# A change to a kernel

A Trainium2 kernel in raw Bass. Each change is traced through the code before it is run; then its result is given, and at the end why.

## The inputs

From the reference program:

~~~python
kernel_name = 'mk_decoder_postln_d1_seqx_r8_5a9664'
~~~

The reference program's inputs, by name, type and shape:

~~~text
x: float32 [64, 64, 128]
ctx_1024: float32 [64, 64, 128]
L0_attn_mask: bool [4, 256]
L0_attn_W_qk: float32 [128, 1024]
L0_attn_W_v: float32 [128, 128]
L0_attn_W_out: float32 [128, 128]
L0_attn_b_out: float32 [128]
L0_attn_conv: float32 [8, 21]
L0_xattn_w_igate: float32 [4, 384]
L0_xattn_b_igate: float32 [4]
L0_xattn_w_fgate: float32 [4, 384]
L0_xattn_b_fgate: float32 [4]
L0_xattn_ln_weight: float32 [128]
L0_ffn_shared_up: float32 [1, 128, 512]
L0_ffn_shared_down: float32 [1, 512, 128]
L0_ffn_routed_up: float32 [8, 128, 512]
L0_ffn_routed_down: float32 [8, 512, 128]
L0_ffn_router_w: float32 [128, 8]
~~~

## The kernel

This version passes the check below. Parts that the changes do not touch are left out, as marked.

~~~python
import concourse.bass as bass
from concourse import mybir
from contextlib import ExitStack
F32 = mybir.dt.float32
F32R = mybir.dt.float32r
BF16 = mybir.dt.bfloat16
I32 = mybir.dt.int32
ALU = mybir.AluOpType
ACT = mybir.ActivationFunctionType
AX = mybir.AxisListType
P = 128
B, S, D = 64, 64, 128
NT = B * S // P
GT = 4
NG = NT // GT
W = GT * P
H, DQ = 8, 64
DV = D // H
MAXPOS = 10
NH, DH = 4, 32
FF, E = 512, 8
# ... lines 22 to 31 stand in the diff
ROW = D + 2
GATE, DEST = D, D + 1
DUMP = 9
REG = B * S + P
NR = NG // 2
# ... lines 37 to 43 stand in the diff
    def __call__(self, ins):
        self.n += 1
        ins.then_inc(self.sem, 1)
        self.eng.wait_ge(self.sem, self.base + self.n)
    def start(self, base):
        self.base, self.n = base, 0
def pause(eng, sem, value, passed):
    eng.wait_ge(sem, value)
    eng.sem_inc(passed, 1)
def spread(ap, shape):
    return ap.unsqueeze(len(shape) - 1).broadcast_to(shape)
def decoder_layer(nc, x, ctx_in, w_qk, w_v, w_out, b_out, conv, w_ig, b_ig, w_fg, b_fg, ln_w,
                  sh_up, sh_down, ro_up, ro_down, router_w, out):
    es = ExitStack()
    def sb(name, shape, dt=F32):
        return es.enter_context(nc.sbuf_tensor(name, shape, dt))
    def sem(name):
        return es.enter_context(nc.semaphore(name))
    pair = es.enter_context(nc.psum_tensor("pair", [P, 2, 512], F32))
    bank = [pair[:, n, :] for n in range(2)]
# ... lines 64 to 66 left out
    out_tok = out.rearrange("(t a) s d -> (a s) t d", a=2)
    conv_pad = nc.dram_tensor("conv_pad", (H, P), F32, kind="Internal").ap()
    slots = nc.dram_tensor("slots", (E * REG + FILL_TILES * P, ROW), F32, kind="Internal").ap()
    routed = nc.dram_tensor("routed", (2 * B * S + DUMP * P, D), F32, kind="Internal").ap()
    tkr = sb("tkr", [P, NT, ROW])
    tok = tkr[:, :, 0:D]
    x2T = sb("x2T", [P, NT * P])
    total_in = sb("total_in", [P, NT, D])
    wup = sb("wup", [P, E * FF])
# ... lines 76 to 78 left out
    ident = sb("ident", [P, P])
# ... lines 80 to 94 left out
    HR = P // GT
# ... lines 96 to 105 left out
    prob = sb("prob", [P, GT, H * S])
# ... lines 107 to 111 left out
    vblk = sb("vblk", [P, GT * 8, 2, DV + 1])
# ... lines 113 to 116 left out
    stats = sb("stats", [P, GT, 6])
# ... lines 118 to 156 left out
    mvf = sb("mvf", [P, NT, 2])
# ... lines 158 to 164 left out
    hotb = sb("hotb", [P, RT, E], BF16)
    psum_e = sb("psum_e", [P, RT])
    p2nd = sb("p2nd", [P, RT])
# ... lines 168 to 191 stand in the diff
    toffi = sb("toffi", [1, ENTRIES], I32)
    prefill = x2T[:, 0:DUMP * ROW].rearrange("p (b r) -> p b r", r=ROW)
    shT = [qblk[a][:, :, :, :].rearrange("p n h s -> p (n h s)").rearrange("p (c w) -> p c w", w=W) for a in range(2)]
    NX = 2 * NP
    xr = [zbuf[:, n * ROW:(n + 1) * ROW] for n in range(NX)]
    yr = [rh[0][:, :, :, :].rearrange("p a h s -> p (a h s)")[:, n * D:(n + 1) * D] for n in range(4)]
    xrT = cT[0][:, 0:2 * P].rearrange("p (a d) -> p a d", a=2)
    wst = [a[:, :, :].rearrange("p a b -> p (a b)") for a in (decay, cmat)]
    wst_hi, wst_lo = ([w[:, 4 * q:4 * q + 4, :].rearrange("p a b -> p (a b)") for q in range(2)] for w in (wq_hi, wq_lo))
    xp_hi, xp_lo = ([w[1][:, q * 2 * P:(q + 1) * 2 * P] for q in range(2)] for w in (xT_hi, xT_lo))
    x2_hi, x2_lo = ([w[:, 4 * n:4 * n + 4, :].rearrange("p a b -> p (a b)") for n in range(2)] for w in (wq_hi, wq_lo))
    sup_hi, sup_lo = xT_hi[0], xT_lo[0]
# ... lines 204 to 209 stand in the diff
    res_ok stat_ok mv_ok lnv_ok rstd_ok x1_ok asteps cs_ok x1T_ps x1T_ok cT_ps cT_ok g_ps
    vc_ps nrm_ok nsq_ok fabs_ok fexp_ok flog_ok igsteps rh_ok mrow_ok emx_ok floor_ok qblk_ok
    vals_ok vald_ok dd_ps decay_ok c_ok u_ps h_ok hsq_ok hva_ok hn_ok hln_ok hrs_ok res1_ok mv1_ok
# ... lines 213 to 234 stand in the diff
        return bank[5 if r < NR - 2 else 6][:, 264:264 + (RT + 1) * E]
    def up_bank(q, b):
        return bank[2 + 2 * q + b]
# ... lines 238 to 243 left out
    def _(sp):
# ... lines 245 to 261 left out
        sp.dma_start(conv_pad, cpad[:, :]).then_inc(s["stored"], 16)
        sp.wait_ge(s["stored"], 16)
        sp.dma_start(hankel, bass.AP(tensor=conv_pad.tensor, offset=0, ap=[[1, S], [P, H], [1, S]])).then_inc(s["ld_hank"], 16)
# ... lines 265 to 267 left out
        for n in range(FILL_TILES // DUMP):
            rows = slice(E * REG + n * DUMP * P, E * REG + (n + 1) * DUMP * P)
            if n > 0:
                sp.wait_ge(s["pr_ps"], 2 * n)
            sp.dma_start(slots[rows, :].rearrange("(b p) r -> p b r", p=P), prefill[:, :, :]).then_inc(s["st_out"], 16)
# ... lines 273 to 284 left out
        def second_copy(g):
# ... lines 286 to 289 left out
            sp.dma_start(tk1[:, r, 0:D], tok[:, r, :]).then_inc(s["tk_ok"], 16)
# ... lines 291 to 301 left out
        sp.dma_start(wup[:, :].rearrange("p (e f) -> p e f", e=E), ro_up.rearrange("e h f -> h e f")).then_inc(s["ld_wup"], 16)
# ... lines 303 to 308 left out
        def load_pair(p, m):
            row = sp.value_load(toffi[0:1, bass.ds(p, 1)], min_val=0, max_val=E * REG - 2 * P)
            both = zbuf[:, 2 * m * ROW:(2 * m + 2) * ROW].rearrange("p (a r) -> p a r", a=2)
            sp.dma_start(both, slots[bass.ds(row, 2 * P), :].rearrange("(a p) r -> p a r", p=P)).then_inc(ld_xr[m], 16)
        def pair_again(i, m):
            for n in (2 * m, 2 * m + 1):
                sp.wait_ge(sc_y[n % 4], 16 * (4 * i - 3 + n // 4))
            load_pair(i * NP + m, m)
# ... lines 317 to 320 left out
        def load_alone(t):
            n = t % NX
            sp.wait_ge(sc_y[n % 4], 16 * ((t - NX) // 4 + 1))
            row = sp.value_load(toffi[0:1, t - MATES:t - MATES + 1], min_val=0, max_val=E * REG + (SLOT_TILES - 1) * P)
            sp.dma_start(xr[n][:, :], slots[bass.ds(row, P), :]).then_inc(ld_xr[n // 2], 16)
        sp.wait_ge(s["toff_ok"], 1)
# ... lines 327 to 331 left out
        for e in range(E):
            row = sp.value_load(padi[0:1, e:e + 1], min_val=0, max_val=E * REG - P)
            sp.dma_start(slots[bass.ds(row, P), :], slots[E * REG + e * P:E * REG + e * P + P, :]).then_inc(s["stored"], 16)
        sp.wait_ge(s["toff_ok"], 2)
        sp.wait_ge(scat[NR - 2], 16 * 2 * RT)
# ... lines 337 to 362 stand in the diff
        st = Steps(pool, s["const_p"])
        def x_lo(g, q):
            pool.wait_ge(s["xhi_ok"], g + 1)
            if not isinstance(g, int) or g >= 2:
                pool.wait_ge(s["z_ps"], H * (g - 1))
            pool.wait_ge(s["xT_ok"], g + 1)
            pool.tensor_tensor(xT_lo[q][:, :], xTp[q][:, :], xT_hi[q][:, :], ALU.subtract).then_inc(s["xlo_ok"], 1)
# ... lines 370 to 376 left out
        st(pool.affine_select(out=ident[:, :], in_=ident[:, :], compare_op=ALU.not_equal, fill=1.0,
                              base=0, pattern=[[-1, P]], channel_multiplier=1))
        st(pool.memset(flip[:, :], 0.0))
        st(pool.affine_select(out=flip[:, :].rearrange("p (a s) -> p a s", a=2), in_=flip[:, :].rearrange("p (a s) -> p a s", a=2),
                              compare_op=ALU.not_equal, fill=1.0, base=1 - S, pattern=[[0, 2], [1, S]], channel_multiplier=1))
        st(pool.memset(trib[:, :], 1.0))
        st(pool.affine_select(out=trib[:, :], in_=trib[:, :], compare_op=ALU.is_gt, fill=0.0, base=0,
                              pattern=[[1, P]], channel_multiplier=-1))
# ... lines 385 to 393 left out
        st(pool.iota(io_full[:, :], [[2 * P, NT // 2]], base=2 * P - 1, channel_multiplier=0, allow_small_or_imprecise_dtypes=True))
        st(pool.iota(io_tau[:, :], [[1, ALONE]], base=0, channel_multiplier=0, allow_small_or_imprecise_dtypes=True))
        st(pool.iota(cum[:, 0, :], [[REG, E]], base=0, channel_multiplier=0, allow_small_or_imprecise_dtypes=True))
        st(pool.iota(tkr[:, :, :].bitcast(I32)[:, :, DEST], [[1, NT]], base=0, channel_multiplier=NT))
        bias_in(0)
        x_lo(1, 1)
        bias_in(1)
# ... lines 401 to 406 stand in the diff
            for n in range(2):
                x_lo(2 * i + n, n)
                bias_in(2 * i + n)
        mst = Steps(pool, s["mask_ok"])
        key = ident[:, :].rearrange("p (i r) -> p i r", i=GT)[:, :, HR // 2:HR]
        tiles = [P, 2 * GT, GT, HR // 2]
# ... lines 413 to 428 left out
        def weighted(g):
# ... lines 430 to 432 left out
            pool.tensor_tensor(hlw[:, :, :].rearrange("p (k h) d -> p k (h d)", k=GT),
                               hst[g % 2][:, :, :].rearrange("p (k h) d -> p k (h d)", k=GT),
                               lnw[:, :].unsqueeze(1).broadcast_to([P, GT, D]), ALU.mult).then_inc(s["hlw_ok"], 1)
        def rows_of(g):
# ... lines 437 to 440 left out
            for h in range(NH // 2, NH):
                pool.tensor_scalar(rh[g % 2][:, :, h, :], amax[:, :].rearrange("p (a s) -> p a s", a=2),
                                   row[:, NH + h:NH + h + 1], row[:, h:h + 1], ALU.mult, ALU.add).then_inc(s["rh_ok"], 1)
        def scatter(n):
# ... lines 445 to 449 left out
            pool.indirect_dma_start(slots, bass.IndirectOffsetOnAxis(ap=slot[:, k, t:t + 1], axis=0),
                                    (tkr, tk1)[k][:, t, :], None).then_inc(scat[g // 2], 16)
# ... lines 452 to 526 left out
        first = IN_B
# ... lines 528 to 559 left out
    def _(act):
# ... lines 561 to 621 left out
        def group_a(g, q, more, turn=True, first=False, front=False):
# ... lines 623 to 687 left out
        group_a(0, 0, True, first=True)
# ... lines 689 to 733 left out
        def group_b(g):
            now, before, last = 0 <= g < NG, 0 <= g - 1 < NG, 0 <= g - 2 < NG
            after, second = 0 <= g + 1 < NG, 0 <= g + 2 < NG
# ... lines 737 to 791 left out
        act.activation(sup_hi[:, :], sup[:, :], ACT.Copy).then_inc(s["xhi_ok"], 1)
# ... lines 793 to 819 left out
        def gelu(t, n):
            act.wait_ge(s["up_ps"], t + 1)
            act.activation(hT[:, n % 2, :], bank[2 + n % 2][:, :], ACT.Gelu).then_inc(s["hT_ok"], 1)
        def w_high(p, q):
            e = act.value_load(texpi[0:1, bass.ds(p, 1)], min_val=0, max_val=E - 1)
            if not (isinstance(p, int) and p < 2):
                act.wait_ge(s["up_ps"], 2 * p - 2)
            act.activation(wst_hi[q], wup[:, bass.ds(e * FF, FF)], ACT.Copy).then_inc(s["wq_ok"], 1)
        def rows_high(p, q):
            act.wait_ge(s["xr_ps"], 2 * p + 2)
            act.activation(xp_hi[q], bank[q][:, 0:2 * P], ACT.Copy).then_inc(s["xhi_ok"], 1)
        def gelu_pair(p, q):
            for b in range(2):
                act.wait_ge(s["up_ps"], 2 * p + b + 1)
                act.activation(prob[:, 2 * q + b, :], up_bank(q, b)[:, :], ACT.Gelu).then_inc(s["hT_ok"], 1)
        def pair_step(p, q, more=True):
            rows_high(p, q)
            gelu_pair(p - 1, 1 - q)
            if more:
                w_high(p + 1, 1 - q)
        act.wait_ge(s["ld_wup"], 16)
        act.wait_ge(s["toff_ok"], 3)
        w_high(0, 0)
        rows_high(0, 0)
# ... lines 844 to 874 stand in the diff
        def warm(n):
            for _ in range(n):
                mm(bank[4][:, 0:P], ident[:, :], ident[:, :], start=True, stop=True)
        def filler(b, n):
            for _ in range(n):
                mm(bank[b][:, 0:P], ident[:, :], ident[:, :], start=True, stop=True)
# ... lines 881 to 892 left out
        def z_mm(g, h):
# ... lines 894 to 900 left out
            mm(bank[4 + h % 2][:, :], wq_hi[:, h, :], xl[:, :], start=False, stop=True).then_inc(s["z_ps"], 1)
        def proj(g, k):
            pe.wait_ge(s["oT_ok"], GT * g + k + 1)
            mm(bank[2 + k % 2][:, 264:264 + D], oT[:, :], wo[:, :], start=True, stop=True).then_inc(s["pr_ps"], 1)
        def out_turn(g, k):
            pe.wait_ge(s["o_ok"], GT * g + k + 1)
            pe.transpose(bank[2 + k % 2][:, 136:136 + P], o[:, :], ident[:, :]).then_inc(s["oT_ps"], 1)
# ... lines 908 to 947 left out
        def group_a(g):
            more, first, last = g + 1 < NG, g == 0, g == NG - 1
# ... lines 950 to 1125 left out
        def ranks(r):
# ... lines 1127 to 1132 left out
            to = places(r)
            mm(to, one_row[:, :], cum[:, r, :].unsqueeze(1).broadcast_to([1, RT + 1, E]), start=True, stop=False,
               skip_group_check=True)
            mm(to[:, 0:RT * E], trib[:, :], hotb[:, :, :].rearrange("p t e -> p (t e)"), start=False, stop=False,
               skip_group_check=True)
# ... lines 1138 to 1151 left out
        def group_b(g):
            now, last = 0 <= g < NG, 0 <= g - 2 < NG
            after, second = 0 <= g + 1 < NG, 0 <= g + 2 < NG
# ... lines 1155 to 1192 left out
            if g == NG - 1:
                pe.wait_ge(s["c_ok"], NT - 1)
# ... lines 1195 to 1199 left out
        pe.wait_ge(s["res_ok"], NT + GT)
        for g in range(NG):
            group_b(g)
        def sh_down_mm(g):
            pe.wait_ge(s["sh_ok"], FC * g + FC)
            if g >= 2:
                pe.wait_ge(s["base_ok"], g - 1)
# ... lines 1207 to 1211 left out
        pe.wait_ge(s["c_ok"], NT)
# ... lines 1213 to 1230 left out
        def expert(t):
            return pe.value_load(texpi[0:1, bass.ds(t, 1)], min_val=0, max_val=E - 1)
        def loads(t):
            m = t % NX // 2
            return len(range(m, MATES, NP)) + len([u for u in range(2 * MATES, min(t + 2, SLOT_TILES)) if u % NX // 2 == m])
        def turn(t):
            if t % 2 == 0:
                pe.wait_ge(ld_xr[t % NX // 2], 16 * loads(t))
# ... lines 1239 to 1248 stand in the diff
            m.then_inc(s["up_ps"], 1)
        def down(t, n):
            e = expert(t - MATES)
            pe.wait_ge(s["hT_ok"], t + 1)
            if not (isinstance(t, int) and t < 2):
                pe.wait_ge(s["y_ok"], t - 1)
# ... lines 1255 to 1258 left out
        def turn_pair(p, m, i):
            pe.wait_ge(ld_xr[m], 16 * (i + 1))
            for a in range(2):
                if a == 0 and not (isinstance(p, int) and p < 2):
                    pe.wait_ge(s["xrT_ok"], 2 * p - 2)
                pe.transpose(bank[m % 2][:, a * P:(a + 1) * P], xr[2 * m + a][:, 0:D], ident[:, :]).then_inc(s["xr_ps"], 1)
        def up_pair(p, q):
            pe.wait_ge(s["wst_ok"], 2 * p + 2)
            pe.wait_ge(s["xrT_ok"], 2 * p + 2)
            for c in range(FC):
                b, k = c // 2, slice(c * P, (c + 1) * P)
                if c % 2 == 0 and not (isinstance(p, int) and p < 2):
                    pe.wait_ge(s["hT_ok"], 2 * p - 3 + b)
# ... lines 1272 to 1275 left out
                if c % 2 == 1:
                    m.then_inc(s["up_ps"], 1)
        def down_pair(p, q):
            e = expert(p)
            pe.wait_ge(s["hT_ok"], 2 * p + 2)
            for a in range(2):
                if not (isinstance(p, int) and p == 0):
                    pe.wait_ge(s["y_ok"], 2 * p + a - 1)
                for c in range(FC):
                    m = mm(bank[6 + a][:, 0:D], hTp[:, q, c // 2, c % 2, a, :],
                           wdn[:, bass.ds(e * (FC * D) + c * D, D)], start=(c == 0), stop=(c == FC - 1))
                m.then_inc(s["y_ps"], 1)
        def pair_step(p, m, i):
            if not (isinstance(p, int) and p < 2):
                turn_pair(p, m, i)
            if not (isinstance(p, int) and p < 1):
                up_pair(p - 1, (m - 1) % 2)
# ... lines 1293 to 1310 stand in the diff
        pe.wait_ge(s["sh_ok"], FC * (NG - 1) + 2)
        turn_pair(0, 0, 0)
        turn_pair(1, 1, 0)
        sh_down_mm(NG - 1)
        pe.wait_ge(s["ld_wdn"], 16)
        for p in range(NP):
            pair_step(p, p, 0)
        pe.wait_ge(s["toff_ok"], 3)
# ... lines 1319 to 1325 stand in the diff
        up_pair(MATES - 1, (MATES - 1) % 2)
        down_pair(MATES - 2, (MATES - 2) % 2)
        turn(first + 1)
        up(first, first)
        down_pair(MATES - 1, (MATES - 1) % 2)
        for t in range(first + 2, SLOT_TILES):
            turn(t)
            up(t - 1, t - 1)
            down(t - 2, t - 2)
# ... lines 1335 to 1343 stand in the diff
        tt, tsc, stt = dve.tensor_tensor, dve.tensor_scalar, dve.scalar_tensor_tensor
        dve.sem_inc(s["res_ok"], GT)
        dve.sem_inc(s["pT_ok"], 1)
        st = Steps(dve, s["vsteps"])
        dve.wait_ge(s["ld_conv"], 16)
        lo = S - 1 - MAXPOS
        nn = 2 * MAXPOS + 1
        dve.tensor_copy(cpad[:, lo:lo + nn], cin[:, :]).then_inc(s["cpad_ok"], 1)
        dve.tensor_copy(cpad[:, 0:lo], cin[:, 0:1].broadcast_to([H, lo])).then_inc(s["cpad_ok"], 1)
        dve.tensor_copy(cpad[:, lo + nn:P], cin[:, nn - 1:nn].broadcast_to([H, P - lo - nn])).then_inc(s["cpad_ok"], 1)
# ... lines 1354 to 1360 left out
        tt(xT_lo[0][:, :], bank[7][:, :], xT_hi[0][:, :], ALU.subtract).then_inc(s["xlo_ok"], 1)
        for w in range(2):
            for e in range(2):
                dve.wait_ge(s["wq_ok"], 2 * w + e + 1)
                stt(wq_cut[1][:, w, :, e, :], wqk_cut[:, w, :, e, :], DQ ** -0.5 if w == 0 else 1.0, wq_cut[0][:, w, :, e, :],
                    ALU.mult, ALU.subtract).then_inc(s["wqlo_ok"], 1)
# ... lines 1367 to 1391 left out
        def layernorm(g, mv_sem, rstd_sem, src, dst, done):
            dve.wait_ge(rstd_sem, g + 1)
            for k in range(GT):
                tsc(dst[:, k, :], src[:, k, :], mv[:, k, 0:1], rstd[:, k:k + 1],
                    ALU.subtract, ALU.mult).then_inc(done, 1)
# ... lines 1397 to 1448 left out
                dve.tensor_copy(al[0][r, k, :, :].rearrange("p a s -> p (a s)"), arow[r, :]).then_inc(s["keys_ok"], 1)
        def group_a(g, first=False, last=False):
# ... lines 1451 to 1474 left out
        group_a(0, first=True)
# ... lines 1476 to 1507 left out
        def variance(g):
# ... lines 1509 to 1511 left out
            stt(hva[:, :], hva[:, :], 1.0 / DH, nsq[:, :], ALU.mult, ALU.add).then_inc(s["hva_ok"], 1)
        def residual_b(g):
            dve.wait_ge(s["hrs_ok"], g + 1)
            dve.wait_ge(s["hlw_ok"], g + 1)
            tt(hlw[:, :, :], hlw[:, :, :], spread(hrs[:, :], [P, GT * NH, DH]), ALU.mult).then_inc(s["hn_ok"], 1)
            dve.wait_ge(s["hn_ok"], g + 1)
            h3 = hlw[:, :, :].rearrange("p (k h) d -> p k (h d)", k=GT)
            tt(res[:, :, :], h3, tok[:, g4(g * GT), :], ALU.add).then_inc(s["res1_ok"], 1)
            dve.wait_ge(s["res1_ok"], g + 1)
        def moments_b(g):
# ... lines 1522 to 1525 left out
            for k in range(GT):
                dve.bn_aggr(mv[:, k, :], stats[:, k, :]).then_inc(s["mv1_ok"], 1)
# ... lines 1528 to 1532 left out
        def route_logits(b):
            dve.wait_ge(s["lg_ok"], 2 * b + 2)
            r(dve.tensor_reduce(m8[:, :], lg[:, :, :], AX.X, ALU.max))
            tt(lg[:, :, :], lg[:, :, :], spread(m8[:, :], full), ALU.subtract).then_inc(s["lmax_ok"], 1)
# ... lines 1537 to 1551 left out
        def route_hot(b):
            r(tt(hot[:, 1, :, :], cand[:, :, :], spread(m8[:, :], full), ALU.is_equal))
            tt(hotb[:, :, :], hot[:, 0, :, :], hot[:, 1, :, :], ALU.add).then_inc(s["hotb_ok"], 1)
        def route_gates(b):
            c = slice(b * RT, b * RT + RT)
            r(dve.reciprocal(tkr[:, c, GATE], psum_e[:, :]))
            r(tt(tk1[:, c, GATE], p2nd[:, :], tkr[:, c, GATE], ALU.mult))
        def route_slots(b):
            dve.wait_ge(s["rank_ps"], b + 1)
            at = places(b)
            dve.tensor_copy(cum[:, b + 1, :], at[0:1, RT * E:(RT + 1) * E]).then_inc(s["cum_ok"], 1)
# ... lines 1563 to 1621 stand in the diff
            stt(total_in[:, r, :], tok[:, r, :], 2.0, bank[4 + g % 2][:, :].rearrange("p (k d) -> p k d", k=GT),
                ALU.mult, ALU.add).then_inc(s["base_ok"], 1)
        def head_sums(g):
            dve.wait_ge(s["cs_ok"], 16 * (g + 1))
            c3 = cs[g % 2][:, :, :].rearrange("p k (h d) -> p (k h) d", h=NH)
            bst(dve.tensor_reduce(vsum[:, :], c3, AX.X, ALU.add))
        def values_d(g):
            c3 = cs[g % 2][:, :, :].rearrange("p k (h d) -> p (k h) d", h=NH)
            stt(vals[g % 2][:, :, :, :].rearrange("p k h d -> p (k h) d")[:, :, 0:DH], spread(vsum[:, :], [P, GT * NH, DH]),
                -1.0 / DH, c3, ALU.mult, ALU.add).then_inc(s["vald_ok"], 1)
# ... lines 1632 to 1732 left out
        def x_out(t, n):
            dve.wait_ge(s["xr_ps"], t + 1)
            dve.tensor_copy(xrT[:, n % 2, :], bank[n % 2][:, 0:P]).then_inc(s["xrT_ok"], 1)
        def w_out(t, n):
            e = dve.value_load(texpi[0:1, bass.ds(t - MATES, 1)], min_val=0, max_val=E - 1)
            if t >= 2 * MATES + 2:
                pause(dve, s["up_ps"], t - 1, s["passed_dve"])
            dve.tensor_copy(wst[n % 2], wup[:, bass.ds(e * FF, FF)]).then_inc(s["wst_ok"], 1)
        def y_out(t, n, times):
            dve.wait_ge(s["y_ps"], t + 1)
            if not (isinstance(t, int) and t < 4):
                dve.wait_ge(sc_y[n % 4], 16 * times)
            tsc(yr[n % 4][:, :], bank[6 + n % 2][:, 0:D], xr[n % NX][:, GATE:GATE + 1], None,
                ALU.mult).then_inc(s["y_ok"], 1)
        def w_low(p, q):
            e = dve.value_load(texpi[0:1, bass.ds(p, 1)], min_val=0, max_val=E - 1)
            pause(dve, s["wq_ok"], 5 + p, s["passed_dve"])
            tt(wst_lo[q], wup[:, bass.ds(e * FF, FF)], wst_hi[q], ALU.subtract).then_inc(s["wst_ok"], 2)
        def rows_low(p, q):
            dve.wait_ge(s["xhi_ok"], 2 * NG + 2 + p)
            tt(xp_lo[q], bank[q][:, 0:2 * P], xp_hi[q], ALU.subtract).then_inc(s["xrT_ok"], 2)
        def pair_step(p, m, i):
            known = isinstance(p, int)
            rows_low(p, m % 2)
            if not known or p >= 2:
                t, n = 2 * p - 4, 2 * m - 4
                y_out(t, n, t // 4 if known else 4 * i + n // 4)
            if not known or p >= 1 and p + 1 < MATES:
                w_low(p + 1, (m + 1) % 2)
            if known and p + 1 == MATES:
                w_out(2 * MATES, 0)
            if not known or p >= 2:
                y_out(t + 1, n + 1, (t + 1) // 4 if known else 4 * i + (n + 1) // 4)
        dve.wait_ge(s["ld_wup"], 16)
        w_low(0, 0)
        rows_low(0, 0)
        w_low(1, 1)
# ... lines 1770 to 1779 stand in the diff
        w_out(first + 1, first + 1)
        y_out(first - 3, first - 3, (first - 3) // 4)
# ... lines 1782 to 1825 stand in the diff
        'L0_ffn_shared_up', 'L0_ffn_shared_down', 'L0_ffn_routed_up', 'L0_ffn_routed_down', 'L0_ffn_router_w']
def kernel(**inputs):
# ... lines 1828 to 1841 left out
~~~

## The check

Each version is built for the chip and then run in the instruction-level simulator with its race detector on. The run must end, and the outputs must be finite and agree with the reference within bounds. A version can fail by a data race, a semaphore race, a deadlock, NaN or inf, wrong values, a read of memory that it has not written, or a refusal by the build. The simulator fills memory that was never written with NaN and refuses most reads of bytes that still belong to an earlier tile.

## Change 1, to the kernel above

~~~diff
--- before.py
+++ after.py
@@ -22,10 +22,14 @@
 FC = FF // P
 FILL_TILES = 2 * NT + E
 SLOT_TILES = FILL_TILES - 1
-PAIRS = (8, 16, 25)
+PAIRS = (8, 16, 24)
 MATES = PAIRS[-1]
 ALONE = SLOT_TILES - 2 * MATES
 ENTRIES = MATES + ALONE
+EARLY = 3 * NT // 4
+EG = EARLY // GT
+FIRST_LATE = 2 * MATES + E
+BY_ACT = FIRST_LATE + 2
 NP = 8
 IN_B = 21
 IN_LOOP = IN_B + 32
@@ -37,7 +41,7 @@
 RT = 2 * GT
 BIG = 1e30
 LN_EPS = 1e-5
-N_CONST, N_TABLES, N_MASK = 16, 23, 17
+N_CONST, N_TABLES, N_MASK = 16, 26, 17
 class Steps:
     def __init__(self, eng, sem):
         self.eng, self.sem, self.base, self.n = eng, sem, 0, 0
@@ -168,24 +172,31 @@
     io_e = sb("io_e", [P, E])
     io_128 = sb("io_128", [1, NT])
     io_full = sb("io_full", [1, NT // 2])
+    io_even = sb("io_even", [1, NT // 2])
+    regs = sb("regs", [1, 2 * E])
     io_tau = sb("io_tau", [1, ALONE])
     io_reg = sb("io_reg", [1, E])
     cum = sb("cum", [1, NR + 1, E])
     one_row = sb("one_row", [1, P])
     sel = sb("sel", [P, 2, RT, E])
     slot = sb("slot", [P, 2, NT], I32)
-    one8 = sb("one8", [1, E])
+    one8 = sb("one8", [1, 2 * E])
     cnt = sb("cnt", [1, E])
     padi = sb("padi", [1, E], I32)
     gt = sb("gt", [1, E, NT])
     ntile = sb("ntile", [1, E])
-    ctile = sb("ctile", [1, E])
-    skip = sb("skip", [1, E])
-    capf = sb("capf", [1, E + 1])
+    ctile = sb("ctile", [1, 2 * E])
+    skip = sb("skip", [1, 2 * E])
+    capf = sb("capf", [1, 2 * E + 1])
     used = sb("used", [1, E + 1])
     more = sb("more", [1, E])
+    begin = sb("begin", [1, 2 * E + 1])
+    left = sb("left", [1, 2 * E])
+    step = sb("step", [1, 2 * E])
     tau0 = sb("tau0", [1, ALONE])
-    tcmp = sb("tcmp", [1, ALONE, E])
+    free = vblk[0:1, :, :, :].rearrange("p t a d -> p (t a d)")
+    tcmp = free[:, 0:ALONE * 2 * E].rearrange("p (n w) -> p n w", n=ALONE)
+    tlate = sb("tlate", [1, ALONE])
     texp = sb("texp", [1, ALONE])
     texpi = sb("texpi", [1, ENTRIES], I32)
     toff = sb("toff", [1, ALONE])
@@ -204,6 +215,7 @@
     hT = prob[:, 2:4, :]
     hTp = prob[:, :, :].rearrange("p (q b) (c a d) -> p q b c a d", q=2, c=2, a=2)
     y0, y1, fin = (a[:, :].rearrange("p (t d) -> p t d", d=D) for a in (wup, wdn, x2T))
+    y0e = tkr[:, :, :].rearrange("p t r -> p (t r)")[:, 0:EARLY * D].rearrange("p (t d) -> p t d", d=D)
     names = """ld_tok ld_tok1 ld_wqk ld_conv ld_hank bias_ok qzero_ok ld_attn ld_small ld_gw ld_wup ld_wdn ld_sh cpad_ok
     const_p const_v wq_ok read_ok prep_ps gw_ok vsteps xT_ps xT_ok xhi_ok xlo_ok
     wqlo_ok z_ps z_ok s_ps v_ps v_ok logit_ok exp_ok pT_ps pT_ok av_ps o_ok oT_ps oT_ok pr_ps
@@ -213,22 +225,25 @@
     rstd1_ok x2_ok bsteps x2T_ps lg_ps lg_ok lmax_ok lexp_ok tokb_ok lnd_ok fl_ps hlw_ok
     tk_ok x2e_ok shift_ok rsteps hotb_ok rank_ps cum_ok slot_ok cnt_ok toff_ok iota_ok
     pre_ok mask_ok shu_ps sh_ok shd_ps shk_ps base_ok xr_ps xrT_ok up_ps wst_ok hT_ok y_ps y_ok passed_pool
-    passed_dve keys_ok passed_pe mv2_ok rstd2_ok fina_ok find_ok tot_ps stored st_out""".split()
+    passed_dve keys_ok passed_pe mv2_ok rstd2_ok fina_ok find_ok tot_ps stored st_out early_ok wsa_ok""".split()
     s = {n: sem(n) for n in names}
     ld_xr = [sem(f"ld_xr{n}") for n in range(NP)]
     sc_y = [sem(f"sc_y{n}") for n in range(4)]
-    ld_y = [sem(f"ld_y{n}") for n in range(NG)]
+    ld_y = [sem(f"ld_y{n}") for n in range(EG)]
     scat = [sem(f"scat{n}") for n in range(NR)]
     al_ok = [sem(f"al_ok{k}") for k in range(GT)]
     def g4(t):
         return bass.ds(t, GT)
     SH_BANK = [0, 1, 7, 3]
-    FIN_BANK = [4, 5, 0, 1, 2, 3, 6, 7]
-    A_TILES = [(3, g + 1) for g in range(NG - 3)] + [(4, NG - 2), (0, NG - 2), (4, NG - 1)]
-    D_TILES = [(1, g + 1) for g in range(NG - 3)] + [(0, NG - 3), (4, NG - 2), (0, NG - 2)]
+    FIN_BANK = {EG: 4, EG + 1: 5}
+    A_TILES = [4, 4, 4, 4, 4, 0, 4, 2]
+    def a_done(g):
+        return len([n for n in range(g + 1) if A_TILES[n] > 0])
+    def d_done(g):
+        return len([n for n in range(g + 1) if A_TILES[n] < GT])
     def total(t):
         g, k = t // GT, t % GT
-        return bank[FIN_BANK[g]][:, k * D:(k + 1) * D]
+        return total_in[:, t, :] if g < EG else bank[FIN_BANK[g]][:, k * D:(k + 1) * D]
     def x_bank(g):
         return bank[4 if g == 0 else 0]
     def places(r):
@@ -337,26 +352,38 @@
         pair_loop(PAIRS[0] // NP, PAIRS[1] // NP)
         sp.wait_ge(s["toff_ok"], 3)
         sp.wait_ge(scat[NR - 1], 16 * 2 * RT)
+        sp.wait_ge(s["stored"], 16 * (1 + E))
         pair_loop(PAIRS[1] // NP, MATES // NP)
-        pair_again(MATES // NP, 0)
         sp.wait_ge(s["toff_ok"], 4)
-        sp.wait_ge(s["stored"], 16 * (1 + E))
         for t in range(2 * MATES, SLOT_TILES):
             load_alone(t)
+        def sums_in(g, first, second):
+            r = slice(g * GT, g * GT + GT)
+            for k, y in enumerate((first, second)):
+                sp.dma_start(y[:, r, :], routed[k * B * S:(k + 1) * B * S, :].rearrange("(p t) d -> p t d", t=NT)[:, r, :])\
+                    .then_inc(ld_y[g % EG], 16)
+        def result_out(g):
+            r = slice(g * GT, g * GT + GT)
+            if A_TILES[g] > 0:
+                sp.wait_ge(s["fina_ok"], a_done(g))
+            if A_TILES[g] < GT:
+                sp.wait_ge(s["find_ok"], d_done(g))
+            sp.dma_start(out_tok[:, r, :], fin[:, r, :]).then_inc(s["stored"], 16)
+        for n in range(4):
+            sp.wait_ge(sc_y[n], 16 * len(range(n, FIRST_LATE, 4)))
+        sp.wait_ge(s["base_ok"], NG)
+        for g in range(EG):
+            if g >= 3:
+                sp.wait_ge(ld_y[g - 3], 32)
+            sums_in(g, y0e, fin)
+        for g in range(2):
+            result_out(g)
         for n in range(4):
             sp.wait_ge(sc_y[n], 16 * len(range(n, SLOT_TILES, 4)))
-        for g in range(NG):
-            r = slice(g * GT, g * GT + GT)
-            if g >= 2:
-                sp.wait_ge(ld_y[max(g - 3, 0)], 32)
-            for k, y in enumerate((y0, y1)):
-                sp.dma_start(y[:, r, :], routed[k * B * S:(k + 1) * B * S, :].rearrange("(p t) d -> p t d", t=NT)[:, r, :])\
-                    .then_inc(ld_y[g], 16)
-        for g in range(NG):
-            r = slice(g * GT, g * GT + GT)
-            sp.wait_ge(s["fina_ok"], A_TILES[g][1])
-            sp.wait_ge(s["find_ok"], D_TILES[g][1])
-            sp.dma_start(out_tok[:, r, :], fin[:, r, :]).then_inc(s["stored"], 16)
+        for g in range(EG, NG):
+            sums_in(g, y0, y1)
+        for g in range(2, NG):
+            result_out(g)
         sp.wait_ge(s["stored"], 16 * (1 + E + NG))
     @block.gpsimd
     def _(pool):
@@ -401,6 +428,9 @@
         st(pool.memset(prefill[:, :, :], 0.0))
         pool.iota(prefill[:, :, :].bitcast(I32)[:, :, DEST], [[P, DUMP]], base=2 * B * S,
                   channel_multiplier=1).then_inc(s["pre_ok"], 1)
+        st(pool.iota(io_even[:, :], [[2 * P, NT // 2]], base=P, channel_multiplier=0, allow_small_or_imprecise_dtypes=True))
+        st(pool.memset(regs[:, :], float(REG)))
+        st(pool.memset(regs[:, E - 1:E], float((1 - E) * REG)))
         for q in range(2):
             pool.memset(qblk[q][:, :, :, :], 0.0).then_inc(s["qzero_ok"], 1)
         with pool.Fori(1, NG // 2) as i:
@@ -844,31 +874,38 @@
         w_high(1, 1)
         for p in range(1, NP):
             pair_step(p, p % 2)
-        with act.Fori(1, MATES // NP) as i:
-            for m in range(NP):
-                pair_step(NP * i + m, m % 2)
-        pair_step(MATES - 1, (MATES - 1) % 2, more=False)
+        for p in range(NP, MATES):
+            pair_step(p, p % 2, more=p + 1 < MATES)
         gelu_pair(MATES - 1, (MATES - 1) % 2)
+        def w_copy(t, n):
+            e = act.value_load(texpi[0:1, t - MATES:t - MATES + 1], min_val=0, max_val=E - 1)
+            act.wait_ge(s["up_ps"], t - 1)
+            act.activation(wst[n % 2], wup[:, bass.ds(e * FF, FF)], ACT.Copy).then_inc(s["wsa_ok"], 1)
         for t in range(2 * MATES, SLOT_TILES):
             gelu(t, t % 2)
+            if BY_ACT <= t + 2 < SLOT_TILES:
+                w_copy(t + 2, t)
         act.preload_act_table_set("natural_log_exp_and_others")
-        def last_rstd(g):
-            r = slice(g * GT, g * GT + GT)
-            act.wait_ge(s["mv2_ok"], GT * g + GT)
+        def last_rstd(n, lo, hi):
+            r = slice(lo * GT, hi * GT)
+            act.wait_ge(s["mv2_ok"], GT * hi)
             act.activation(lnf[:, r], mvf[:, r, 1], ACT.Ln, bias=eps[:, 0:1]).then_inc(s["lnv_ok"], 1)
-            act.wait_ge(s["lnv_ok"], 2 * NG + g + 1)
+            act.wait_ge(s["lnv_ok"], 2 * NG + n + 1)
             act.activation(rstdf[:, r], lnf[:, r], ACT.Exp, scale=-0.5).then_inc(s["rstd2_ok"], 1)
-        def last_act(g):
-            act.wait_ge(s["shift_ok"], min(g + 1, NG - 1))
-            for t in range(g * GT, g * GT + A_TILES[g][0]):
+        def last_act(g, shifts):
+            act.wait_ge(s["shift_ok"], shifts)
+            for t in range(g * GT, g * GT + A_TILES[g]):
                 m = act.activation(fin[:, t, :], total(t), ACT.Identity, scale=rstdf[:, t:t + 1], bias=shift[:, t:t + 1])
             m.then_inc(s["fina_ok"], 1)
-        last_rstd(0)
-        for g in range(NG - 2):
-            last_rstd(g + 1)
-            last_act(g)
-        last_rstd(NG - 1)
-        last_act(NG - 1)
+        last_rstd(0, 0, EG - 2)
+        for g in range(EG - 2):
+            last_act(g, 1)
+        last_rstd(1, EG - 2, EG)
+        last_act(EG - 2, 2)
+        last_rstd(2, EG, EG + 1)
+        last_act(EG, 3)
+        last_rstd(3, EG + 1, NG)
+        last_act(NG - 1, 4)
     @block.tensor
     def _(pe):
         mm = pe.matmul
@@ -1239,10 +1276,12 @@
             pe.wait_ge(s["xrT_ok"], max(t - 1, 2 * MATES))
             pe.transpose(bank[t % 2][:, 0:P], xr[t % NX][:, 0:D], ident[:, :]).then_inc(s["xr_ps"], 1)
         def up(t, n):
-            pe.wait_ge(s["wst_ok"], t + 1)
+            if t >= BY_ACT:
+                pe.wait_ge(s["wsa_ok"], t - BY_ACT + 1)
+            else:
+                pe.wait_ge(s["wst_ok"], t + 1)
             pe.wait_ge(s["xrT_ok"], t + 1)
-            if not (isinstance(t, int) and t < 2):
-                pe.wait_ge(s["hT_ok"], t - 1)
+            pe.wait_ge(s["hT_ok"], t - 1)
             for c in range(FC):
                 m = mm(bank[2 + n % 2][:, c * P:(c + 1) * P], wst[n % 2][:, c * P:(c + 1) * P], xrT[:, n % 2, :],
                        start=True, stop=True)
@@ -1293,18 +1332,12 @@
             if not (isinstance(p, int) and p < 2):
                 down_pair(p - 2, m % 2)
         def base_in(g):
-            if g == 0:
-                pe.wait_ge(s["base_ok"], NG)
-            if g == 2:
-                pe.wait_ge(s["xrT_ok"], SLOT_TILES)
-            if g == 4:
-                pe.wait_ge(s["hT_ok"], SLOT_TILES)
-            if g == 6:
-                pe.wait_ge(s["y_ok"], SLOT_TILES)
+            pe.wait_ge(s["base_ok"], NG)
+            pe.wait_ge(s["hT_ok"], 2 * MATES)
             mm(bank[FIN_BANK[g]][:, :], ident[:, :], total_in[:, g * GT:g * GT + GT, :], start=True, stop=False, skip_group_check=True)
         def sums(g):
             r = slice(g * GT, g * GT + GT)
-            pe.wait_ge(ld_y[g], 32)
+            pe.wait_ge(ld_y[g - EG], 64)
             mm(bank[FIN_BANK[g]][:, :], ident[:, :], y0[:, r, :], start=False, stop=False, skip_group_check=True)
             mm(bank[FIN_BANK[g]][:, :], ident[:, :], y1[:, r, :], start=False, stop=True, skip_group_check=True).then_inc(s["tot_ps"], 1)
         pe.wait_ge(s["toff_ok"], 1)
@@ -1319,7 +1352,6 @@
         with pe.Fori(PAIRS[0] // NP, MATES // NP) as i:
             for m in range(NP):
                 pair_step(i * NP + m, m, i)
-        pair_step(MATES - 1, (MATES - 1) % NP, MATES // NP)
         pe.wait_ge(s["toff_ok"], 4)
         first = 2 * MATES
         turn(first)
@@ -1335,9 +1367,9 @@
         up(SLOT_TILES - 1, SLOT_TILES - 1)
         down(SLOT_TILES - 2, SLOT_TILES - 2)
         down(SLOT_TILES - 1, SLOT_TILES - 1)
-        for g in range(NG):
+        for g in range(EG, NG):
             base_in(g)
-        for g in range(NG):
+        for g in range(EG, NG):
             sums(g)
     @block.vector
     def _(dve):
@@ -1563,59 +1595,83 @@
             r(tt(sel[:, :, :, :], at[:, 0:RT * E].rearrange("p (t e) -> p t e", e=E).unsqueeze(1).broadcast_to([P, 2, RT, E]),
                  hot[:, :, :, :], ALU.mult))
             dve.tensor_reduce(slot[:, :, b * RT:b * RT + RT], sel[:, :, :, :], AX.X, ALU.max).then_inc(s["slot_ok"], 1)
-        def tiles_of(rows, edge):
+        def tiles_of(rows, edge, to):
             r(tt(cnt[:, :], rows, io_reg[:, :], ALU.subtract))
             n = edge.shape[-1]
             r(tt(gt[:, :, 0:n], spread(cnt[:, :], [1, E, n]), edge[:, :].unsqueeze(1).broadcast_to([1, E, n]), ALU.is_gt))
-            r(dve.tensor_reduce(ntile[:, :], gt[:, :, 0:n], AX.X, ALU.add))
-        def table(lo, n, tau, unit):
-            tiles, to = [1, n, E], slice(lo, lo + n)
-            r(tt(tcmp[:, 0:n, :], ctile[:, :].unsqueeze(1).broadcast_to(tiles), spread(io_tau[:, 0:n], tiles), ALU.is_le))
-            r(dve.tensor_reduce(texp[:, 0:n], tcmp[:, 0:n, :], AX.X, ALU.add))
-            r(tsc(texp[:, 0:n], texp[:, 0:n], float(E - 1), None, ALU.min))
+            r(dve.tensor_reduce(to, gt[:, :, 0:n], AX.X, ALU.add))
+        def table(lo, n, tau, unit, lists):
+            w = lists * E
+            tiles, to = [1, n, w], slice(lo, lo + n)
+            r(tt(tcmp[:, 0:n, 0:w], ctile[:, 0:w].unsqueeze(1).broadcast_to(tiles), spread(io_tau[:, 0:n], tiles), ALU.is_le))
+            r(dve.tensor_reduce(texp[:, 0:n], tcmp[:, 0:n, 0:w], AX.X, ALU.add))
+            r(tsc(texp[:, 0:n], texp[:, 0:n], float(w - 1), None, ALU.min))
+            if lists == 2:
+                r(tsc(tlate[:, 0:n], texp[:, 0:n], float(E), float(E), ALU.is_ge, ALU.mult))
+                r(tt(texp[:, 0:n], texp[:, 0:n], tlate[:, 0:n], ALU.subtract))
             r(dve.tensor_copy(texpi[:, to], texp[:, 0:n]))
-            r(tt(tcmp[:, 0:n, :], tcmp[:, 0:n, :], skip[:, :].unsqueeze(1).broadcast_to(tiles), ALU.mult))
-            r(dve.tensor_reduce(toff[:, 0:n], tcmp[:, 0:n, :], AX.X, ALU.add))
+            r(tt(tcmp[:, 0:n, 0:w], tcmp[:, 0:n, 0:w], skip[:, 0:w].unsqueeze(1).broadcast_to(tiles), ALU.mult))
+            r(dve.tensor_reduce(toff[:, 0:n], tcmp[:, 0:n, 0:w], AX.X, ALU.add))
             r(stt(toff[:, 0:n], tau[:, 0:n], float(unit), toff[:, 0:n], ALU.mult, ALU.add))
             dve.tensor_copy(toffi[:, to], toff[:, 0:n]).then_inc(s["toff_ok"], 1)
-        def spend(n, first=False):
-            r(tsc(capf[:, 1:E + 1], ctile[:, :], float(n), None, ALU.min))
+        def spend(n, lists=1, first=False):
+            w = lists * E
+            r(tsc(capf[:, 1:w + 1], ctile[:, 0:w], float(n), None, ALU.min))
             if first:
                 r(tt(used[:, 0:E], capf[:, 1:E + 1], capf[:, 0:E], ALU.subtract))
             else:
-                r(tt(gt[:, :, 0], capf[:, 1:E + 1], capf[:, 0:E], ALU.subtract))
-                r(tt(used[:, 0:E], used[:, 0:E], gt[:, :, 0], ALU.add))
+                for k in range(lists):
+                    r(tt(more[:, :], capf[:, k * E + 1:(k + 1) * E + 1], capf[:, k * E:(k + 1) * E], ALU.subtract))
+                    r(tt(used[:, 0:E], used[:, 0:E], more[:, :], ALU.add))
         def first_table():
             dve.wait_ge(s["cum_ok"], NR // 2)
-            tiles_of(cum[:, NR // 2, :], io_full)
-            r(dve.tensor_tensor_scan(ctile[:, :], one8[:, :], ntile[:, :], 0.0, ALU.mult, ALU.add))
-            r(tsc(skip[:, :], ntile[:, :], -2.0 * P, float(REG), ALU.mult, ALU.add))
-            table(0, PAIRS[0], io_tau, 2 * P)
+            tiles_of(cum[:, NR // 2, :], io_full, ntile[:, :])
+            r(dve.tensor_tensor_scan(ctile[:, 0:E], one8[:, 0:E], ntile[:, :], 0.0, ALU.mult, ALU.add))
+            r(tsc(skip[:, 0:E], ntile[:, :], -2.0 * P, float(REG), ALU.mult, ALU.add))
+            table(0, PAIRS[0], io_tau, 2 * P, 1)
             r(dve.memset(capf[:, 0:1], 0.0))
             r(dve.memset(used[:, E:E + 1], 0.0))
+            r(dve.memset(begin[:, 2 * E:2 * E + 1], 0.0))
             spend(PAIRS[0], first=True)
-        def next_table(n, rows, edge, lo, count, unit):
-            tiles_of(rows, edge)
+        def second_table():
+            dve.wait_ge(s["cum_ok"], NR - 1)
+            tiles_of(cum[:, NR - 1, :], io_full, ntile[:, :])
             r(tt(more[:, :], used[:, 1:E + 1], used[:, 0:E], ALU.subtract))
             r(tsc(tau0[:, :], io_tau[:, :], used[:, 0:1], None, ALU.add))
             r(tt(ntile[:, :], ntile[:, :], used[:, 0:E], ALU.subtract))
-            r(dve.tensor_tensor_scan(ctile[:, :], one8[:, :], ntile[:, :], 0.0, ALU.mult, ALU.add))
+            r(dve.tensor_tensor_scan(ctile[:, 0:E], one8[:, 0:E], ntile[:, :], 0.0, ALU.mult, ALU.add))
             r(tt(ntile[:, :], more[:, :], ntile[:, :], ALU.subtract))
-            r(tsc(skip[:, :], ntile[:, :], float(unit), float(REG), ALU.mult, ALU.add))
+            r(tsc(skip[:, 0:E], ntile[:, :], float(2 * P), float(REG), ALU.mult, ALU.add))
+            dve.wait_ge(s["toff_ok"], 1)
+            table(PAIRS[0], PAIRS[1] - PAIRS[0], tau0, 2 * P, 1)
+            spend(PAIRS[1] - PAIRS[0])
+        def two_lists(n, lo, count, unit):
+            r(dve.tensor_tensor_scan(ctile[:, :], one8[:, :], left[:, :], 0.0, ALU.mult, ALU.add))
+            r(tt(step[:, :], begin[:, 1:2 * E + 1], begin[:, 0:2 * E], ALU.subtract))
+            r(tt(step[:, :], step[:, :], left[:, :], ALU.subtract))
+            r(stt(skip[:, :], step[:, :], float(unit), regs[:, :], ALU.mult, ALU.add))
+            r(tsc(tau0[:, :], io_tau[:, :], begin[:, 0:1], None, ALU.add))
             dve.wait_ge(s["toff_ok"], n)
-            table(lo, count, tau0, unit)
-        def second_table():
-            dve.wait_ge(s["cum_ok"], NR - 1)
-            next_table(1, cum[:, NR - 1, :], io_full, PAIRS[0], PAIRS[1] - PAIRS[0], 2 * P)
-            spend(PAIRS[1] - PAIRS[0])
+            table(lo, count, tau0, unit, 2)
         def third_table():
             dve.wait_ge(s["cum_ok"], NR)
             dve.tensor_copy(padi[:, :], cum[:, NR, :]).then_inc(s["cnt_ok"], 1)
-            next_table(2, cum[:, NR, :], io_full, PAIRS[1], MATES - PAIRS[1], 2 * P)
-            spend(MATES - PAIRS[1])
-            r(tsc(used[:, 0:E], used[:, 0:E], 2.0, None, ALU.mult))
+            r(dve.tensor_copy(begin[:, 0:E], used[:, 0:E]))
+            tiles_of(cum[:, NR - 1, :], io_even, begin[:, E:2 * E])
+            tiles_of(cum[:, NR, :], io_even, left[:, E:2 * E])
+            r(tt(left[:, 0:E], begin[:, E:2 * E], begin[:, 0:E], ALU.subtract))
+            r(tt(left[:, E:2 * E], left[:, E:2 * E], begin[:, E:2 * E], ALU.subtract))
+            two_lists(2, PAIRS[1], MATES - PAIRS[1], 2 * P)
+            spend(MATES - PAIRS[1], lists=2)
+            r(tsc(begin[:, 0:E], used[:, 0:E], 2.0, None, ALU.mult))
         def alone_table():
-            next_table(3, cum[:, NR, :], io_128, MATES, ALONE, P)
+            tiles_of(cum[:, NR - 1, :], io_128, left[:, 0:E])
+            tiles_of(cum[:, NR, :], io_128, left[:, E:2 * E])
+            r(tt(left[:, 0:E], left[:, 0:E], begin[:, 0:E], ALU.subtract))
+            r(tsc(left[:, 0:E], left[:, 0:E], 0.0, None, ALU.max))
+            r(tt(begin[:, E:2 * E], begin[:, 0:E], left[:, 0:E], ALU.add))
+            r(tt(left[:, E:2 * E], left[:, E:2 * E], begin[:, E:2 * E], ALU.subtract))
+            two_lists(3, MATES, ALONE, P)
         def base(g):
             dve.wait_ge(s["shd_ps"], g + 1)
             r = slice(g * GT, g * GT + GT)
@@ -1770,10 +1826,8 @@
         base(7)
         for p in range(1, NP):
             pair_step(p, p, 0)
-        with dve.Fori(1, MATES // NP) as i:
-            for m in range(NP):
-                pair_step(i * NP + m, m, i)
-        pair_step(MATES - 1, (MATES - 1) % NP, MATES // NP)
+        for p in range(NP, MATES):
+            pair_step(p, p % NP, p // NP)
         first = 2 * MATES
         x_out(first, first)
         y_out(first - 4, first - 4, (first - 4) // 4)
@@ -1782,44 +1836,73 @@
         x_out(first + 1, first + 1)
         y_out(first - 2, first - 2, (first - 2) // 4)
         y_out(first - 1, first - 1, (first - 1) // 4)
+        def early_add(q):
+            if q % 2 == 0:
+                dve.wait_ge(ld_y[q // 2], 32)
+            r = slice(2 * q, 2 * q + 2)
+            tt(y0e[:, r, :], y0e[:, r, :], fin[:, r, :], ALU.add).then_inc(s["early_ok"], 1)
+        def early_total(q):
+            dve.wait_ge(s["early_ok"], 2 * q + 1)
+            r = slice(2 * q, 2 * q + 2)
+            tt(total_in[:, r, :], y0e[:, r, :], total_in[:, r, :], ALU.add).then_inc(s["early_ok"], 1)
+        def early_stats(q):
+            dve.wait_ge(s["early_ok"], 2 * q + 2)
+            if q >= 2:
+                dve.wait_ge(s["mv2_ok"], 2 * (q - 1))
+            for k in range(2):
+                m = dve.bn_stats(stats[:, 2 * (q % 2) + k, :], total(2 * q + k))
+            m.then_inc(s["stat_ok"], 1)
+        def early_mean(q):
+            dve.wait_ge(s["stat_ok"], NT + q + 1)
+            for k in range(2):
+                dve.bn_aggr(mvf[:, 2 * q + k, :], stats[:, 2 * (q % 2) + k, :]).then_inc(s["mv2_ok"], 1)
         for t in range(first + 2, SLOT_TILES):
-            w_out(t, t)
+            if t < BY_ACT:
+                w_out(t, t)
             x_out(t, t)
+            q = t - FIRST_LATE - 5
+            if 0 <= q < 2 * EG:
+                early_add(q)
+            if 0 <= q - 1 < 2 * EG:
+                early_mean(q - 1)
             y_out(t - 2, t - 2, (t - 2) // 4)
+            if 0 <= q < 2 * EG:
+                early_total(q)
+                early_stats(q)
+        in_loop = SLOT_TILES - FIRST_LATE - 5
+        early_mean(in_loop - 1)
         y_out(SLOT_TILES - 2, SLOT_TILES - 2, (SLOT_TILES - 2) // 4)
         y_out(SLOT_TILES - 1, SLOT_TILES - 1, (SLOT_TILES - 1) // 4)
         def statistics(g):
-            dve.wait_ge(s["tot_ps"], g + 1)
-            if g >= 1:
-                dve.wait_ge(s["mv2_ok"], GT * g)
+            dve.wait_ge(s["tot_ps"], g - EG + 1)
+            dve.wait_ge(s["mv2_ok"], GT * g)
             for k in range(GT):
                 m = dve.bn_stats(stats[:, k, :], total(g * GT + k))
             m.then_inc(s["stat_ok"], 1)
-            pause(dve, s["stat_ok"], NT + g + 1, s["passed_dve"])
+            pause(dve, s["stat_ok"], NT + EG + g + 1, s["passed_dve"])
             for k in range(GT):
                 dve.bn_aggr(mvf[:, g * GT + k, :], stats[:, k, :]).then_inc(s["mv2_ok"], 1)
-        def shifts(g):
-            r = slice(g * GT, g * GT + GT)
-            dve.wait_ge(s["rstd2_ok"], g + 1)
+        def shifts(n, lo, hi):
+            r = slice(lo * GT, hi * GT)
+            dve.wait_ge(s["rstd2_ok"], n + 1)
             stt(shift[:, r], mvf[:, r, 0], -1.0, rstdf[:, r], ALU.mult, ALU.mult).then_inc(s["shift_ok"], 1)
-        def fourth(g, lo, hi):
-            if g != NG - 2:
-                dve.wait_ge(s["fina_ok"], A_TILES[g][1])
-            for t in range(g * GT + lo, g * GT + hi):
+        def rest(g):
+            for t in range(g * GT + A_TILES[g], g * GT + GT):
                 m = tsc(fin[:, t, :], total(t), mvf[:, t, 0:1], rstdf[:, t:t + 1], ALU.subtract, ALU.mult)
-            if hi == GT:
-                m.then_inc(s["find_ok"], 1)
-        statistics(0)
-        for g in range(1, NG):
-            statistics(g)
-            if g != NG - 1:
-                shifts(g - 1)
-            if 2 <= g < NG - 1:
-                fourth(g - 2, GT - 1, GT)
-        dve.wait_ge(s["rstd2_ok"], NG - 1)
-        fourth(NG - 2, 0, 1)
-        shifts(NG - 1)
-        fourth(NG - 2, 1, GT)
+            m.then_inc(s["find_ok"], 1)
+        shifts(0, 0, EG - 2)
+        for q in range(in_loop, 2 * EG):
+            early_add(q)
+            early_total(q)
+            early_stats(q)
+            early_mean(q)
+        shifts(1, EG - 2, EG)
+        rest(EG - 1)
+        statistics(EG)
+        shifts(2, EG, EG + 1)
+        statistics(NG - 1)
+        shifts(3, EG + 1, NG)
+        rest(NG - 1)
     es.close()
 _INS = ['x', 'ctx_1024', 'L0_attn_W_qk', 'L0_attn_W_v', 'L0_attn_W_out', 'L0_attn_b_out', 'L0_attn_conv',
         'L0_xattn_w_igate', 'L0_xattn_b_igate', 'L0_xattn_w_fgate', 'L0_xattn_b_fgate', 'L0_xattn_ln_weight',
~~~

### Trace

1. Hunks in order.
- Constants: `PAIRS` ends at 24, so MATES=24, SLOT_TILES=71, ALONE=23, ENTRIES=47, EARLY=24, EG=6, FIRST_LATE=56, BY_ACT=58; N_TABLES 23→26.
- SBUF: new `io_even`, `regs`, `begin`, `left`, `step`, `tlate`; wider `one8`, `ctile`, `skip`, `capf`; `tcmp` moves onto `vblk`; `y0e` lies on `tkr`.
- Semaphores `early_ok`, `wsa_ok`; `ld_y` has 6 entries; `A_TILES`, `a_done`, `d_done`, `total` change.
- SP: `stored` wait moved, the extra pair dropped, early sums loaded, results stored in two parts.
- Pool: three setup steps.
- ACT: pair loop unrolled, `w_copy`, final phase regrouped.
- PE: `up` waits, `base_in`, `sums`, last single pair dropped.
- DVE: two-list tables, unrolled pairs, early sums and statistics, final order.

2. Setup steps. `regs` is REG except index 7, set to (1-8)*REG. Its 16 entries sum to 7-7+8 = 8 REG, so a tile past both lists starts at E*REG, the fill area. This closes.

3. Tables. `tcmp` needs at most 23*16=368 elements; `vblk` has 32*2*17=1088. In the third table, `begin[:, 0:E]` comes from `used`, `begin[:, E:2*E]` and `left[:, E:2*E]` from `tiles_of`, `left[:, 0:E]` from the subtraction, and `begin[:, 2*E]` from the memset. All are written before the scan. `tlate` maps 8..15 to 0..7. The writer of the whole `one8` is in lines left out.

4. Do all early rows sit in tiles 0..55? Early blocks give 6144 rows, fewer than 56 tiles after rounding up. `io_even` counts floor(tiles/2) pairs per expert. If those pairs fit in 24, at most one early tile per expert remains, in tiles 48..55. If they do not fit, all 48 paired tiles are early and fewer than 8 remain. This closes, and the `stored` wait now precedes pairs that can hold padded rows.

5. SP loads. `load_alone(48)` waits `sc_y[0]` at 16*9, which covers tile 32, the last user of `xr[0]`. `load_alone(70)` waits for tile 54 at 16*14. Neither needs a tile beyond 55, so DVE's wait on `ld_y[0]` at t=61 forms no cycle. `ld_y[0]` is reused by group 6 only after SP waited for 32 on it; `sums` then waits for 64, both transfers in full. By the Trainium skill's DMA page only the full count shows that data landed, and these waits ask for the full count.

6. Early sums. SP waits `base_ok` NG before overwriting `tkr`, so `base` has finished reading `tok`. `early_total(q)` waits 2q+1 and `early_stats(q)` waits 2q+2, matching one increment per add. `early_stats(q)` waits `mv2_ok` 2(q-1), which is the mean of q-2 on the same half of `stats`. Ten q values run in the loop, so `mv2_ok` reaches 20 before `shifts(0, ...)`; ACT needs 16. The last two bring 24, which `statistics(6)` needs. `stat_ok` is then NT+12, and the pause asks NT+6+6+1=NT+13. This closes.

7. Final stores. `a_done` gives 1..5, 5, 6, 7; ACT increments for g=0..4, 6, 7. `d_done(5)`=1 and `d_done(7)`=2 match `rest(5)` and `rest(7)`. This closes.

8. `w_copy`. At t=56 ACT copies tile 58 after `up_ps` 57, so the reads of `wst[0]` by tile 56 are over. `texpi[34]` is read after `gelu(56)`, whose `up_ps` follows PE's `toff_ok` 4. `up(58)` waits `wsa_ok` 1. Index 46 is inside 47 entries. This closes.

9. Unrolled pairs. DVE p=8, m=0: t=12, n=-4, so `xr[-4 % 16]` is xr[12] and the bank is 6; correct. p=23 ends with `w_out(48, 0)`. ACT p=23 has `more=False`. Counts for `xrT_ok`, `up_ps` and `hT_ok` reach 48 at the end of pair 23. This closes for counts.

10. Handover from pairs to single tiles, where MATES changed parity. The last pair is now 23 with q=1; it was 24 with q=0. PSUM for `up(48, 48)`: it writes bank 2. Pair 22 used banks 2 and 3, and `hT_ok` 47 shows its gelus (46) done. Pair 23 uses banks 4 and 5. No bank conflict.

11. The hidden activations at the same handover. `gelu_pair` writes `prob[:, 2 * q + b, :]`, so pair 23 holds its values in `prob[:, 2]` and `prob[:, 3]`. `hT = prob[:, 2:4, :]`, so `gelu(48, 0)` writes `prob[:, 2]`. Is pair 23 already consumed by then? PE issues `turn(48)`, `up_pair(23, 1)`, `down_pair(22, 0)`, `turn(49)`, `up(48, 48)`, and only then `down_pair(MATES - 1, (MATES - 1) % 2)`, which is `down_pair(23, 1)`. That one reads `hTp[:, 1, c // 2, c % 2, a, :]`, the same `prob[:, 2:4]`.

12. The only wait in `gelu` is `act.wait_ge(s["up_ps"], t + 1)`, here 49. `up(48)` supplies it before `down_pair(23)` is even issued. ACT program order adds only its own `gelu_pair(23, 1)`, the producer. Nothing in ACT's path waits on `y_ps` or `y_ok`. So a write of `prob[:, 2]` is unordered with PE's read of it. `down_pair(23)` additionally waits `y_ok` 45 and then 46, which leaves more room for the overwrite. The architecture page of the Trainium skill says that engines run in parallel and are ordered only through semaphores.

13. Test against MATES=25. The last pair was 24 with q=0 in `prob[:, 0:2]`, while `gelu(50)` wrote `prob[:, 2]`. The q=1 pair was 23, and its `down_pair` came before `up(50)` on PE, so `up_ps` 51 covered it. The new parity removes exactly that protection. `gelu(49, 1)` on `prob[:, 3]`: `up(49)` comes after `down_pair(23)` in PE order, so only slot 2 is exposed.

14. Forecast. The unordered pair is ACT's `gelu(48, 0)` write against PE's `down_pair(23, 1)` read of `prob[:, 2, :]`, present on every schedule. Wrong expert outputs would be the consequence, but the race detector should report the conflict first. The other traced counts and addresses close.

Verdict before the run: it fails with a data race (chance of passing: 4 in 100).

### Result

The version failed with a data race.

~~~text
RaceCondition: Single-core race (core 0)
WRITE(prob) without proper synchronization with prior op READ(prob) which is PE instruction #2806, but this WRITE is only synchronized with PE instructions through #2805.
Prior Instruction I-7728 :  PE Matmult out=[dt.float32@bank6_set:[[512, 128], [1, 128]]] in=[dt.float32@wdn_set:R[PE_tmp_7726][[4096, 128], [1, 128]], dt.float32@prob_set+1024:[[2048, 128], [1, 128]]] start_tensor_calc=True stop_tensor_calc=False tile_size=(128, 128) tile_position=(0, 0) 
Current Instruction I-3296 : ACT Activation wait:S[up_ps]>=49 out=[dt.float32@prob_set+1024:[[2048, 128], [1, 512]]] in=[dt.float32@bank2_set:[[512, 128], [1, 512]], 0, 1, 0] func=ActivationFunctionType.Gelu  update:S[hT_ok]++1
~~~

## Trying a fix

Steps 11 to 13 found it. The WRITE(prob) at prob_set+1024 waiting up_ps>=49 is ACT's `gelu(48, 0)`; the prior READ, PE #2806, is a matmul of `down_pair(23, 1)` into bank6. ACT is synchronized only through #2805. The repair must put `down_pair` before the `up(first, first)` that gives 49.

~~~diff
--- before.py
+++ after.py
@@ -1359,6 +1359,6 @@
         down_pair(MATES - 2, (MATES - 2) % 2)
         turn(first + 1)
+        down_pair(MATES - 1, (MATES - 1) % 2)
         up(first, first)
-        down_pair(MATES - 1, (MATES - 1) % 2)
         for t in range(first + 2, SLOT_TILES):
             turn(t)
~~~

With the swap, up_ps 49 follows all reads of pair 23, so both halves of `hT` are free. The new risk is a cycle: `down_pair(23, 1)` needs hT_ok 48 and y_ok 46. Pair 23's gelus and `y_out(45)` supply them, and neither needs `up(48)`; the first pause on up_ps 49 comes later, at tile 50. The early sums and regrouped ending never ran past this point, so a hidden fault remains the main risk. Chance of passing: 82 in 100.

The patched version failed with a data race.

~~~text
PsumBankConflict: PSUM bank conflict (core 0): Activation READ(bank5) and the earlier DVE READ(bank5) both use PSUM bank 5, partitions 0-31, and nothing orders them: the earlier instruction is DVE instruction #999 and engine Activation is only synchronized with DVE instructions through #997. Two engines may not access one 2048-byte PSUM bank within the same 32-partition quadrant at the same time, reads included and whether or not their bytes overlap (here partitions 0-127 on DVE and 0-127 on Activation): the bank is one single-ported RAM per partition and the hardware does not arbitrate. On trn2 the NEFF runs to completion and NRT reports TRAINIUM_NC_ERROR_TYPE_PSUM_COLLISION (NRT_EXEC_COMPLETED_WITH_ERR, code 1004), a colliding read can return corrupted data and a colliding Activation or DVE write is mostly dropped; measured for every pairing of a PE write, an Activation read or write and a DVE read or write in one block, clean across quadrants and across banks. Order the two with a semaphore wait, or put them on different banks. (neuron-cc's scheduler fences such pairs, in a pass c
~~~

### A second try, on top of the first

The run shows that the `prob` race is gone and a second fault, which it hid, now shows. Group 7 has `A_TILES[7] = 2` and `FIN_BANK` puts its sums in bank 5. ACT's `last_act(NG - 1, 4)` reads tiles 28 and 29 there after shift_ok 4. DVE raises that count in `shifts(3, ...)`, then `rest(7)` reads tiles 30 and 31 from the same bank with no wait. This fits the numbers: ACT is synchronized through #997, likely that shift, and #999 is likely the second read of `rest(7)`. The message is cut after the remedy. The change set it off by dropping the fina_ok wait that `fourth` had. `rest` can wait for ACT's part wherever a group in PSUM is shared. Groups 5 and 6 are not shared, so group 7 is the only place.

~~~diff
--- before.py
+++ after.py
@@ -1888,4 +1888,6 @@
             stt(shift[:, r], mvf[:, r, 0], -1.0, rstdf[:, r], ALU.mult, ALU.mult).then_inc(s["shift_ok"], 1)
         def rest(g):
+            if A_TILES[g] > 0:
+                dve.wait_ge(s["fina_ok"], a_done(g))
             for t in range(g * GT + A_TILES[g], g * GT + GT):
                 m = tsc(fin[:, t, :], total(t), mvf[:, t, 0:1], rstdf[:, t:t + 1], ALU.subtract, ALU.mult)
~~~

`rest(7)` now waits for fina_ok 7, the last of ACT's seven increments, so ACT's reads of bank 5 end first. ACT needs only shift_ok 4, raised before the wait, so no cycle forms. `rest(5)` keeps no wait and reads SBUF. Group 6 in bank 4 belongs to ACT alone, and DVE is on bank 5 by then. The remaining risk is a later fault in the stores or in the values of the two-list tables. Chance of passing: 88 in 100.

The patched version passed the check.

The run confirms that ordering bank 5 cures the second fault and, with the first patch kept, passes; no chip ran it. Given up: PE's `up(48)` ahead of `down_pair(23, 1)`, and the overlap of ACT's and DVE's halves of group 7. In try 1, "must put `down_pair` before" is too strong: a wait on `y_ps` 48 in `gelu(48, 0)` orders it too. No further place shows.

## Why change 1 failed

For `prob`, the deciding rule is in the code: a count protects a buffer only if it is raised after the last read of that buffer. With `MATES` at 25 the parity gave that: the last pair lay in slots 0 and 1, and pair 23 was read before `up(50, 50)`. A chip is exposed too: late matmuls of pair 23 could read tile 48's activations (not run).

The second fault has another rule. By the Trainium skill's PSUM page, two engines may not use one bank and quadrant at once, even to read different columns. Before the change, `fourth` waited for ACT's `fina_ok` in each group it shared with ACT, and it skipped the wait only for group `NG - 2`, which DVE handled alone. A `shift_ok` wait orders ACT after the statistics, but says nothing about the reads in `rest` that follow the shift.

The trace in hindsight. Steps 11 to 13 decided the first failure and hold.

One detail is false, in step 9: "p=23 ends with `w_out(48, 0)`". In DVE's `pair_step`, `y_out(t + 1, ...)` still follows that call, here for tile 43. The counts in step 9 hold, and the forecast does not rest on this order.

Step 7 checked counts for the stores and not who reads bank 5 at the same time, so the trace missed the second fault. Its counts hold: the patch relies on `a_done(7)` being 7.

Step 3 left the writer of the wider `one8` open, on omitted lines. The patched version's pass settles that doubt, and the later phases, for the inputs of the check.

To carry over. When a constant that sets the parity of a double buffer's last use changes, recheck which half the next phase writes first, and whether the semaphore it waits on is raised after the last read of that half. When work on one PSUM bank and 32-partition quadrant is split between two engines, check that a wait separates their accesses, reads included.
